# A change to a kernel

A Trainium2 kernel in raw Bass. Each change is traced through the code before it is run; then its result is given, and at the end why.

## The inputs

The reference program's inputs, by name, type and shape:

~~~text
x: float32 [16, 128, 256]
ctx_2048: float32 [16, 128, 256]
mask_Bx1xSxS_fk0: float32 [16, 1, 128, 128]
g_xattn: float32 [2]
g_ffn: float32 [2]
L0_xattn_theta_w: float32 [64, 128]
L0_xattn_theta_b: float32 [64]
L0_xattn_phi_w: float32 [64, 128]
L0_xattn_phi_b: float32 [64]
L0_xattn_g_w: float32 [64, 128]
L0_xattn_g_b: float32 [64]
L0_xattn_ln_gamma: float32 [64, 256]
L0_xattn_ln_beta: float32 [64, 256]
L0_xattn_out_w: float32 [128, 64]
L0_xattn_out_b: float32 [128]
L0_ffn_gate_w: float32 [64, 256]
L0_ffn_w_gate: float32 [64, 256, 176]
L0_ffn_w_up: float32 [64, 256, 176]
L0_ffn_w_down: float32 [64, 176, 256]
L0_ffn_sw_gate: float32 [256, 352]
L0_ffn_sw_up: float32 [256, 352]
L0_ffn_sw_down: float32 [352, 256]
L1_xattn_Wq: float32 [256, 256]
L1_xattn_Wk: float32 [256, 256]
L1_xattn_Wv: float32 [256, 256]
L1_xattn_Wo: float32 [256, 256]
L1_xattn_gate: float32 [1, 32, 1, 1]
L1_ffn_gate_weight: float32 [8, 256]
L1_ffn_w1: float32 [8, 256, 256]
L1_ffn_w2: float32 [8, 256, 256]
~~~

## The kernel

This version passes the check below. Parts that the changes do not touch are left out, as marked.

~~~python
import concourse.bass as bass
from concourse import mybir
from contextlib import ExitStack
import numpy as np
F32 = mybir.dt.float32
BF16 = mybir.dt.bfloat16
U32 = mybir.dt.uint32
I32 = mybir.dt.int32
ACT = mybir.ActivationFunctionType
ALU = mybir.AluOpType
AX = mybir.AxisListType
P = 128
B, S, H = 16, 128, 256
TOK = B * S
HC = H // P
LAT = 64
# ... lines 17 to 22 left out
NH, HD = 32, 8
# ... lines 24 to 26 left out
EPS = 1e-5
# ... lines 28 to 30 left out
W1 = 4
# ... lines 32 to 35 left out
    def one(self):
        self.n += 1
        return 1
# ... lines 39 to 41 left out
def rsqrt(nc, dve, done, count, y, v, half, t):
    vec = nc.vector
    vec.tensor_scalar(t.bitcast(I32), v.bitcast(I32), 1, None, ALU.arith_shift_right).then_inc(done, count.one())
    dve.wait_ge(done, count.n)
    vec.tensor_scalar(y.bitcast(I32), t.bitcast(I32), -1.0, float(RSQRT_MAGIC), ALU.mult, ALU.add).then_inc(done, count.one())
    dve.wait_ge(done, count.n)
    for _ in range(3):
        vec.scalar_tensor_tensor(t, y, -0.5, y, ALU.mult, ALU.mult).then_inc(done, count.one())
        dve.wait_ge(done, count.n)
        vec.tensor_tensor(half, t, v, ALU.mult).then_inc(done, count.one())
        dve.wait_ge(done, count.n)
        vec.scalar_tensor_tensor(y, half, 1.5, y, ALU.add, ALU.mult).then_inc(done, count.one())
        dve.wait_ge(done, count.n)
def build(nc, x, ctx, ctxT, mask, gates, theta_w, theta_b, phi_w, phi_b, g_w, g_b, gamma, beta, out_w, out_b,
# ... lines 56 to 60 left out
    with ExitStack() as whole:
# ... lines 62 to 65 left out
        pb = [whole.enter_context(nc.psum_tensor(f"bank{i}", [P, 512], F32)) for i in range(8)]
        X = sb("X", [P, B, H])
# ... lines 68 to 70 left out
        tanh_g = sb("tanh_g", [P, 4])
# ... lines 72 to 74 left out
        rs_t, rs_h = sb("rs_t", [P, W1]), sb("rs_h", [P, W1])
# ... lines 76 to 82 left out
        dve_done, pool_done = sem("dve_done"), sem("pool_done")
        one_ready = sem("one_ready")
        pe_passed, pool_passed = sem("pe_passed"), sem("pool_passed")
        consts_in, zero_made, zero_out = sem("consts_in"), sem("zero_made"), sem("zero_out")
        tanh_made, hgate_made, shared_in = sem("tanh_made"), sem("hgate_made"), sem("shared_in")
        def which_slots(nc, pool, count, p):
# ... lines 89 to 91 left out
            nc.gpsimd.tensor_scalar(iota_t[:, :], iota_t[:, :], float(P), None, ALU.add).then_inc(pool_done, count.one())
# ... lines 93 to 100 left out
        with ExitStack() as ph:
# ... lines 102 to 104 left out
            thw, phw, gw = (sb(n, [P, LAT], where=ph) for n in ("thw", "phw", "gw"))
            thb, phb = (sb(n, [LAT, 1], where=ph) for n in ("thb", "phb"))
            gb = sb("gb", [P, 2, LAT], where=ph)
            gam, bet = (sb(n, [LAT, H], where=ph) for n in ("gam", "bet"))
            ow, ob = sb("ow", [LAT, P], where=ph), sb("ob", [P, 1], where=ph)
            mean64 = sb("mean64", [LAT, LAT], where=ph)
# ... lines 111 to 115 left out
            wx = [sb(f"wx{p}", [P, H], where=ph) for p in range(2)]
            th = [sb(f"th{p}", [LAT, 2 * H], where=ph) for p in range(W1)]
            gx = [sb(f"gx{p}", [P, 2, LAT], where=ph) for p in range(W1)]
            pr = [sb(f"pr{p}", [P, 2, H], where=ph) for p in range(W1)]
            prT = [sb(f"prT{p}", [P, 2, H], where=ph) for p in range(W1)]
            hh = [sb(f"hh{p}", [LAT, H], where=ph) for p in range(W1)]
# ... lines 122 to 124 left out
            st = sb("st", [P, W1, 6], where=ph)
            mv = sb("mv", [P, W1, 2], where=ph)
            mvv = sb("mvv", [P, W1], where=ph)
            rstd = sb("rstd", [P, W1], where=ph)
            st2 = sb("st2", [LAT, W1, 2], where=ph)
            nmax = sb("nmax", [P, W1, 2], where=ph)
            psm = sb("psm", [P, W1, 2], where=ph)
            rin = sb("rin", [P, W1, 2], where=ph)
            t8 = sb("t8", [P, W1, 8], where=ph)
            i8 = sb("i8", [P, W1, 8], U32, where=ph)
            i8f = sb("i8f", [P, W1, 8], where=ph)
            ex = sb("ex", [P, W1, E1], where=ph)
            eq = sb("eq", [P, 2, K1, E1], where=ph)
            mf = sb("mf", [P, 2, E1], where=ph)
            mb = sb("mb", [P, W1, E1], BF16, where=ph)
# ... lines 140 to 146 stand in the diff
            s = {n: sem(n) for n in names}
            row_out = [sem(f"row_out{p}") for p in range(W1)]
            bank_a = [pb[2 * p] for p in range(W1)]
            bank_b = [pb[2 * p + 1] for p in range(W1)]
            NIT = B // W1
            with nc.Block() as block:
                @block.sync
                def _(sp):
                    def load_batches(it):
                        sp.dma_start(X[:, bass.ds(it * W1, W1), :], x[:, bass.ds(it * W1, W1), :]).then_inc(s["x_in"], 16)
                        sp.dma_start(CX[:, bass.ds(it * W1, W1), :], ctx[:, bass.ds(it * W1, W1), :]).then_inc(s["x_in"], 16)
                    load_batches(0)
                    for dst, src in ((phw, phi_w), (thw, theta_w), (gw, g_w), (thb, theta_b), (phb, phi_b), (idn, ident),
                                     (gam, gamma), (bet, beta), (ow, out_w), (ob, out_b), (upr, upper)):
                        sp.dma_start(dst[:, :], src).then_inc(consts_in, 16)
                    sp.dma_start(gb[:, :, :], g_b.rearrange("(a c l) -> a c l", a=1, c=1).to_broadcast([P, 2, LAT])).then_inc(consts_in, 16)
                    sp.dma_start(tanh_g[:, :], gates.rearrange("(a n) -> a n", a=1).to_broadcast([P, 4])).then_inc(consts_in, 16)
# ... lines 164 to 169 left out
                    def store_rows(it):
                        for p in range(W1):
                            sp.wait_ge(s["row_ready"], it * W1 + p + 1)
                            sp.dma_start(rows1[bass.ds((it * W1 + p) * P, P), :], row[:, p, :]).then_inc(row_out[p], 16)
# ... lines 174 to 193 left out
                def _(pool):
# ... lines 195 to 197 left out
                    pool.wait_ge(pool_done, did.n)
                    gp.iota(iota_c[:, :], [[1, CAP1]], base=0, channel_multiplier=0, allow_small_or_imprecise_dtypes=True).then_inc(pool_done, did.one())
                    pool.wait_ge(pool_done, did.n)
                    gp.iota(iota_t[:, :], [[1, P]], base=0, channel_multiplier=0, allow_small_or_imprecise_dtypes=True).then_inc(pool_done, did.one())
                    pool.wait_ge(pool_done, did.n)
                    gp.memset(mean64[:, :], 1.0 / LAT).then_inc(pool_done, did.one())
                    pool.wait_ge(pool_done, did.n)
                    gp.memset(ones_b[:, :], 1.0).then_inc(pool_done, did.one())
                    pool.wait_ge(pool_done, did.n)
                    pool.sem_inc(zero_made, 1)
                    pool.sem_inc(pool_done, -did.restart())
                @block.scalar
                def _(act):
# ... lines 211 to 216 stand in the diff
                            sc.activation(th[p][:, 0:H], bank_a[p][0:LAT, 0:H], ACT.Identity, bias=phb[:, 0:1])
                            sc.activation(th[p][:, H:2 * H], bank_a[p][0:LAT, H:2 * H], ACT.Identity, bias=thb[:, 0:1]).then_inc(s["pt_sb"], 1)
                        for p in range(W1):
                            act.wait_ge(s["nm_ready"], it * W1 + p + 1)
                            for c in range(2):
# ... lines 222 to 227 stand in the diff
                        for p in range(W1):
                            act.wait_ge(s["hn_ready"], it * W1 + p + 1)
                            sc.activation(hh[p][:, :], hh[p][:, :], ACT.Relu).then_inc(s["h_ready"], 1)
                        for p in range(W1):
                            act.wait_ge(s["xt_ready"], it * W1 + p + 1)
                            sc.activation(xT[p][:, :, :], bank_a[p][:, 0:H], ACT.Copy).then_inc(s["xT_sb"], 1)
                        for p in range(W1):
                            act.wait_ge(s["lnm_ready"], it * W1 + p + 1)
                            sc.activation(ex[:, p, :], bank_b[p][:, 448:512], ACT.Exp, bias=nmax[:, p, 0:1],
                                          accum_out=psm[:, p, 0:1]).then_inc(s["e_ready"], 1)
                        for p in range(W1):
                            act.wait_ge(s["gu_ready"], it * W1 + p + 1)
                            sc.activation(sg[p][:, 0:2, :], bank_a[p][:, 0:256], ACT.Silu)
                            sc.activation(sg[p][0:96, 2, :], bank_a[p][0:96, 256:384], ACT.Silu).then_inc(s["sg_ready"], 1)
# ... lines 242 to 253 stand in the diff
                    dve.wait_ge(dve_done, did.n)
                    v.memset(before[:, 0, :], 0.0).then_inc(dve_done, did.one())
                    dve.wait_ge(dve_done, did.n)
                    for _ in range(W1):
                        dve.sem_inc(s["banks_free"], 1)
                    dve.wait_ge(zero_made, 2)
                    dve.wait_ge(dve_done, did.n)
                    dve.sem_inc(dve_done, -did.restart())
# ... lines 262 to 270 stand in the diff
                    def slots_of(it, p):
                        v.tensor_tensor(G[p][:, :, :], cumc[:, p, :].unsqueeze(2).to_broadcast([P, E1, CAP1]),
                                        iota_c[:, :].unsqueeze(1).to_broadcast([P, E1, CAP1]), ALU.is_le).then_inc(s["G_ready"], 1)
                    def add_slots(it, p):
# ... lines 275 to 311 stand in the diff
                        v.scalar_tensor_tensor(mvv[0:LAT, :], mv[0:LAT, :, 1], EPS, mvv[0:LAT, :], ALU.add, ALU.subtract).then_inc(dve_done, did.one())
                        dve.wait_ge(dve_done, did.n)
                        rsqrt(nc, dve, dve_done, did, rstd[0:LAT, :], mvv[0:LAT, :], rs_h[0:LAT, :], rs_t[0:LAT, :])
                        for p in range(W1):
                            v.scalar_tensor_tensor(hh[p][:, :], bank_a[p][0:LAT, 0:H], mv[0:LAT, p, 0:1], gam[:, :], ALU.subtract, ALU.mult).then_inc(dve_done, did.one())
                            if p:
                                v.scalar_tensor_tensor(hh[p - 1][:, :], hh[p - 1][:, :], rstd[0:LAT, p - 1:p], bet[:, :], ALU.mult, ALU.add).then_inc(s["hn_ready"], 1)
                            dve.wait_ge(dve_done, did.n)
# ... lines 320 to 333 stand in the diff
                                                    ALU.subtract, ALU.mult).then_inc(s["xn2_ready"], 1)
                        for p in range(W1):
                            dve.wait_ge(s["lg_ready"], it * W1 + p + 1)
                            v.tensor_reduce(nmax[:, p, 0:1], bank_b[p][:, 448:512], axis=AX.X, op=ALU.max, negate=True).then_inc(s["lnm_ready"], 1)
                        for p in range(0, W1, 2):
                            two = slice(p, p + 2)
                            dve.wait_ge(s["e_ready"], it * W1 + p + 2)
                            v.reciprocal(rin[:, two, 0], psm[:, two, 0]).then_inc(dve_done, did.one())
                            dve.wait_ge(dve_done, did.n)
                            v.tensor_tensor(ex[:, two, :], ex[:, two, :], rin[:, two, 0:1].to_broadcast([P, 2, E1]), ALU.mult).then_inc(dve_done, did.one())
                            dve.wait_ge(dve_done, did.n)
                            v.max(t8[:, p, :], ex[:, p, :]).then_inc(dve_done, did.one())
                            v.max(t8[:, p + 1, :], ex[:, p + 1, :]).then_inc(dve_done, did.one())
# ... lines 347 to 356 left out
                            v.tensor_reduce(mf[:, :, :], eq[:, :, :, :].rearrange("p q k e -> p q e k"), axis=AX.X, op=ALU.add).then_inc(dve_done, did.one())
# ... lines 358 to 360 left out
                            dve.wait_ge(dve_done, did.n)
                            for q in range(p, p + 2):
                                v.tensor_tensor(before[:, q + 1, :], before[:, q, :], mb[:, q, :], ALU.add).then_inc(dve_done, did.one())
                                dve.wait_ge(dve_done, did.n)
                            dve.sem_inc(s["mb_ready"], 2)
                            dve.sem_inc(s["row_ready"], 2)
                        for p in range(W1):
                            dve.wait_ge(s["sg_ready"], it * W1 + p + 1)
                            v.tensor_tensor(sg[p][:, 0:2, :], sg[p][:, 0:2, :], bank_b[p][:, 0:256].rearrange("p (c t) -> p c t", c=2), ALU.mult).then_inc(dve_done, did.one())
                            v.tensor_tensor(sg[p][0:96, 2, :], sg[p][0:96, 2, :], bank_b[p][0:96, 256:384], ALU.mult).then_inc(dve_done, did.one())
                            dve.wait_ge(dve_done, did.n)
                            dve.sem_inc(s["hs_ready"], 1)
# ... lines 373 to 378 stand in the diff
                            xb = X[:, bass.ds(it * W1 + p, 1), :].rearrange("p a h -> p (a h)")
                            v.scalar_tensor_tensor(xb, bank_a[p][:, 0:H], tanh_g[:, 2:3], xb, ALU.mult, ALU.add).then_inc(dve_done, did.one())
                            dve.wait_ge(dve_done, did.n)
# ... lines 382 to 387 stand in the diff
                    dve.wait_ge(dve_done, did.n)
                    dve.sem_inc(dve_done, -did.restart())
# ... lines 390 to 396 stand in the diff
                    dve.wait_ge(dve_done, did.n)
                    v.tensor_copy(idx1[:, :], idx1f[:, :]).then_inc(dve_done, did.one())
                    dve.wait_ge(dve_done, did.n)
                    dve.wait_ge(dve_done, did.n)
                    dve.sem_inc(dve_done, -did.restart())
                @block.tensor
                def _(pe):
                    t = nc.tensor
                    pe.wait_ge(consts_in, CONSTS1)
                    pe.wait_ge(zero_made, 2)
                    def slots(it, p):
                        pe.wait_ge(s["G_ready"], it * W1 + p + 1)
                        gf = G[p][:, :, :].rearrange("p e c -> p (e c)")
                        for j in range(SLOTS1 // P):
                            last = t.matmul(bank_b[p][:, 384 + j:385 + j], gf[:, j * P:(j + 1) * P], ones_b[:, 0:1], start=True, stop=True)
                        last.then_inc(s["ix_ready"], 1)
                    with pe.Fori(0, NIT) as it:
                        for p in range(W1):
                            pe.wait_ge(s["banks_free"], it * W1 + p + 1)
                            pe.wait_ge(s["xn_ready"], it * W1 + p + 1)
                            t.matmul(bank_a[p][0:LAT, 0:H], phw[:, :], xn[p][:, :], start=True, stop=True)
                            t.matmul(bank_a[p][0:LAT, H:2 * H], thw[:, :], CX[:, bass.ds(it * W1 + p, 1), :].rearrange("p a h -> p (a h)"),
                                     start=True, stop=True).then_inc(s["pt_ready"], 1)
                            for c in range(2):
                                last = t.matmul(bank_b[p][:, c * LAT:(c + 1) * LAT], xn[p][:, c * P:(c + 1) * P], gw[:, :], start=True, stop=True)
                            last.then_inc(s["gxp_ready"], 1)
                        for p in range(W1):
                            pe.wait_ge(s["pt_sb"], it * W1 + p + 1)
                            for c in range(2):
# ... lines 426 to 434 stand in the diff
                                    last = t.transpose(bank_b[p][:, c * H + tc * P:c * H + (tc + 1) * P], pr[p][:, tc, c * P:(c + 1) * P], idn[:, :])
                            last.then_inc(s["ptr_ready"], 1)
                        for p in range(W1):
                            pe.wait_ge(s["prT_sb"], it * W1 + p + 1)
# ... lines 439 to 448 stand in the diff
                        for p in range(W1):
                            pe.wait_ge(s["xn2_ready"], it * W1 + p + 1)
                            for c in range(HC):
                                last = t.transpose(bank_a[p][:, c * P:(c + 1) * P], row[:, p, c * P:(c + 1) * P], idn[:, :])
                            last.then_inc(s["xt_ready"], 1)
                        pe.wait_ge(shared_in, 16 * 4)
                        for p in range(W1):
                            pe.wait_ge(s["xT_sb"], it * W1 + p + 1)
                            for c in range(HC):
                                last = t.matmul(bank_b[p][:, 448:512], xT[p][:, c, :], g1w[:, c, :], start=c == 0, stop=c == HC - 1)
                            last.then_inc(s["lg_ready"], 1)
                        for k, banks in enumerate((bank_a, bank_b)):
# ... lines 461 to 469 left out
                        for p in range(W1):
                            pe.wait_ge(s["hs_ready"], it * W1 + p + 1)
                            pe.wait_ge(s["mb_ready"], it * W1 + p + 1)
                            t.matmul(bank_b[p][:, 448:512], upr[:, :], mb[:, p, :], start=True, stop=False)
                            t.matmul(bank_b[p][:, 448:512], ones_b[:, :], before[:, p, :], start=False, stop=True).then_inc(s["cum_ready"], 1)
                            for j, (o, m) in enumerate(ISC):
                                last = t.matmul(bank_a[p][:, 0:H], sg[p][0:m, j, :], sdn[0:m, j, :], start=j == 0, stop=j == 2)
# ... lines 477 to 480 left out
        with ExitStack() as ph:
# ... lines 482 to 500 left out
            with nc.Block() as block:
                @block.sync
                def _(sp):
                    sp.dma_start(qrt[:, :], quarter).then_inc(consts_in, 16)
                    with sp.Fori(1, NIT) as it:
                        for r in range(R2):
                            sp.wait_ge(s["ug_ready"], (it - 1) * R2 + r + 1)
                            sp.dma_start(wgu_sb[r][:, :, :, :], w_gu[:, bass.ds((it * R2 + r) * 4, 4), :, :]).then_inc(experts_in[r], 16)
                            sp.wait_ge(s["y_ready"], (it - 1) * R2 + r + 1)
                            sp.dma_start(wd_sb[r][:, :, :, :], w_d[:, bass.ds((it * R2 + r) * 4, 4), :, :]).then_inc(down_in[r], 16)
                @block.gpsimd
                def _(pool):
# ... lines 513 to 515 left out
                    with pool.Fori(0, NIT) as it:
                        for r in range(R2):
                            pool.wait_ge(s["slots_free"], it * R2 + r + 1)
                            gp.tensor_copy(idxc[r][:, :], idx1[:, bass.ds(it * R2 + r, 1)]).then_inc(pool_done, did.one())
                            pool.wait_ge(pool_done, did.n)
                            pool.indirect_dma_start(xs[r][:, :], None, rows1, bass.IndirectOffsetOnAxis(ap=idxc[r][:, :], axis=0),
# ... lines 522 to 529 left out
                def _(act):
                    sc = nc.scalar
                    def rows(n, q):
                        act.wait_ge(s["st_ready"], n)
                        sc.activation(xsT[q][:, :, :], pb[q][:, 0:H], ACT.Copy).then_inc(s["xsT_sb"], 1)
                    def gates(n, q):
                        act.wait_ge(s["ug_ready"], n)
                        sc.activation(hm[q][:, :], pb[2 + q][:, 0:I1], ACT.Silu).then_inc(s["silu_ready"], 1)
                    def step(it, r, has1, has2):
# ... lines 539 to 542 left out
                        sc.activation(hT[q][:, :, :], pb[4 + q][0:I1H, 0:2 * P], ACT.Copy).then_inc(s["hT_sb"], 1)
# ... lines 544 to 550 left out
                def _(dve):
# ... lines 552 to 555 left out
                    def hidden(j, r, loads):
                        q = r % 2
                        dve.wait_ge(slots_in[r], loads)
                        v.tensor_tensor(w4[:, q, :], xs[r][:, bass.ds(H + j * 4, 4)], qrt[:, :], ALU.mult).then_inc(dve_done, did.one())
                        dve.wait_ge(dve_done, did.n)
                        v.tensor_reduce(ws[:, q:q + 1], w4[:, q, :], axis=AX.X, op=ALU.add).then_inc(dve_done, did.one())
# ... lines 562 to 565 left out
                    def step(it, r, has1, has2):
# ... lines 567 to 573 left out
                        part = [parts[:, bass.ds(j, 1), k, :].rearrange("p a h -> p (a h)") for k in range(3)]
# ... lines 575 to 633 left out
        with ExitStack() as ph:
# ... lines 635 to 652 left out
            pr = [sb(f"pc{i}", [P, 4, P], where=ph) for i in range(3)] + [sb("pc3", [P, 4, P], where=ph)]
# ... lines 654 to 663 left out
            st = sb("stc", [P, 2, 6], where=ph)
            mv = sb("mvc", [P, 2, 2], where=ph)
            mvv, rstd = sb("mvvc", [P, 2], where=ph), sb("rstdc", [P, 2], where=ph)
# ... lines 667 to 673 left out
            names = ["comb_ready", "comb_taken", "xc_ready", "xcT_ready", "xcT_sb", "qk_ready", "qk_sb", "ka_ready",
# ... lines 675 to 678 left out
                     "sc_ready", "nm_ready", "p_ready", "tr_ready", "evac_main", "evac_ad", "pv_done",
# ... lines 680 to 692 left out
            with nc.Block() as block:
                @block.sync
                def _(sp):
                    for dst, src in ((wq, wqkv), (wo_sb, wo), (g2w, gate2_w)):
                        sp.dma_start(dst[:, :, :], src).then_inc(consts_in, 16)
                    for dst, src in ((cosv, cos), (sinv, sin), (grp, group)):
                        sp.dma_start(dst[:, :], src).then_inc(consts_in, 16)
# ... lines 700 to 702 left out
                    def load(b, p):
                        sp.wait_ge(s["cin_free"], b + 1)
                        sp.dma_start(cT[p][:, :, :], ctxT[bass.ds(b, 1), :, :, :].rearrange("a p c t -> p (a c) t")).then_inc(ctx_in[p], 16)
                        sp.dma_start(mk[p][:, :], mask[bass.ds(b, 1), :, :].rearrange("a p k -> p (a k)")).then_inc(ctx_in[p], 16)
# ... lines 707 to 726 left out
                def _(pool):
# ... lines 728 to 739 left out
                    def rope(b):
# ... lines 741 to 749 left out
                        gp.tensor_tensor(q4, q4, r4, ALU.add).then_inc(pool_done, did.one())
# ... lines 751 to 765 left out
                    def scatter(b, p):
                        pool.wait_ge(s["sl_ready"], b + 1)
                        pool.sem_inc(pool_passed, 1)
                        pool.indirect_dma_start(rows2, bass.IndirectOffsetOnAxis(ap=sl[p][:, :], axis=0), xn4[p][:, :], None,
# ... lines 770 to 802 left out
                def _(act):
                    sc = nc.scalar
                    act.wait_ge(consts_in, CONSTS3)
                    sc.activation(hg[:, :], hg[:, :], ACT.Tanh).then_inc(hgate_made, 1)
                    act.wait_ge(s["buffers_made"], 1)
                    def hook(k, b, p, has1, end1, end2):
                        if end2 and k == 2:
                            act.wait_ge(s["x4T_ready"], b - 1)
                            sc.activation(x4T[:, :, :], mb_[:, 0:H], ACT.Copy).then_inc(s["x4T_sb"], 1)
                        if end2 and k == 5:
                            act.wait_ge(s["ln_ready"], b - 1)
                            sc.activation(e8[:, :], c8[:, :], ACT.Exp, bias=sm[:, 0:1], accum_out=sm[:, 1:2]).then_inc(s["e8_ready"], 1)
                        if k == 6 and (has1 or end2):
                            act.wait_ge(s["xcT_ready"], b + 2)
                            lo, hi = 0 if has1 else H, H + E2 if end2 else H
                            last = sc.activation(xT[:, lo:hi], mb_[:, lo:hi], ACT.Copy)
                            last.then_inc(s["xcT_sb"], 1)
                        if has1 and k == 7:
                            act.wait_ge(s["qk_ready"], b + 2)
                            sc.activation(qk[:, :, :, :], mb_[:, :], ACT.Copy).then_inc(s["qk_sb"], 1)
                        if has1 and k == 8:
                            act.wait_ge(s["ka_ready"], b + 2)
                            sc.activation(ak[:, :], mb_[:, 0:H], ACT.Copy)
                            sc.activation(vv[1 - p][1][:, :, 0:HD], mb_[:, H:2 * H].rearrange("p (h d) -> p h d", d=HD), ACT.Copy).then_inc(s["ka_sb"], 1)
                        if has1 and k == 9:
                            act.wait_ge(s["v_ready"], b + 2)
                            sc.activation(vv[1 - p][0][:, :, 0:HD], mb_[:, 0:H].rearrange("p (h d) -> p h d", d=HD), ACT.Copy)
                            sc.activation(kT[:, 1, :, :], mb_[:, H:2 * H], ACT.Copy).then_inc(s["v_sb"], 1)
                        if has1 and k == 10:
                            act.wait_ge(s["qkT_ready"], b + 2)
                            sc.activation(qT[1 - p][:, :, :], mb_[:, 0:H], ACT.Copy, scale=float(HD) ** -0.5)
                            sc.activation(kT[:, 0, :, :], mb_[:, H:2 * H], ACT.Copy).then_inc(s["qkT_sb"], 1)
                        if end1 and k == 11:
                            act.wait_ge(s["aT_ready"], b)
                            sc.activation(atT[:, :, :], mb_[:, 0:H], ACT.Copy).then_inc(s["aT_sb"], 1)
                    def evacuate(b, w):
                        if w < NM:
                            act.wait_ge(s["tr_ready"], b * U + w + 1)
                            sc.activation(prT[w % 2][:, :, :], trp[:, :], ACT.Copy).then_inc(s["evac_main"], 1)
                    def outputs(b, w):
                        act.wait_ge(s["ot_ready"], b * 4 + w // 4 + 1)
                        sc.activation(ots[w // 4 % 2][:, :, :], otb[w // 4 % 2][:, :], ACT.Copy).then_inc(s["ot_sb"], 1)
                    def turn(b, p, has1, end1, end2, first=False):
                        for u in range(U):
# ... lines 847 to 854 left out
                            for h in range(4):
                                last = sc.activation(pr[u % 4][:, h, :], score[u % 4][:, h * P:(h + 1) * P], ACT.Exp, bias=nm[:, u % 4, h:h + 1])
                            last.then_inc(s["p_ready"], 1)
# ... lines 858 to 875 left out
                def _(dve):
# ... lines 877 to 882 left out
                    def batch(b):
                        return X[:, bass.ds(b, 1), :].rearrange("p a h -> p (a h)")
                    def normalise(i, a, done, count, dst, src):
                        dve.wait_ge(done, count.n)
                        y, w, t, half = rstd[:, a:a + 1], mvv[:, a:a + 1], rs_t[:, a:a + 1], rs_h[:, a:a + 1]
                        if i == 0:
                            v.bn_stats(st[:, a, :], src).then_inc(done, count.one())
                        if i == 1:
                            v.bn_aggr(mv[:, a, :], st[:, a, :]).then_inc(done, count.one())
                        if i == 2:
                            v.tensor_scalar(w, mv[:, a, 1:2], EPS, None, ALU.add).then_inc(done, count.one())
                        if i == 3:
                            v.tensor_scalar(t.bitcast(I32), w.bitcast(I32), 1, None, ALU.arith_shift_right).then_inc(done, count.one())
                        if i == 4:
                            v.tensor_scalar(y.bitcast(I32), t.bitcast(I32), -1.0, float(RSQRT_MAGIC), ALU.mult, ALU.add).then_inc(done, count.one())
# ... lines 898 to 901 left out
                        if i in (7, 10, 13):
                            v.scalar_tensor_tensor(y, half, 1.5, y, ALU.add, ALU.mult).then_inc(done, count.one())
                        if i == 14:
                            v.tensor_scalar(dst, src, mv[:, a, 0:1], y, ALU.subtract, ALU.mult).then_inc(done, count.one())
                    def combined(b, slot):
                        if slot == 4:
                            dve.wait_ge(s["comb_ready"], b + 1)
                            v.scalar_tensor_tensor(batch(b), mb_[:, 0:H], tanh_g[:, 2:3], batch(b), ALU.mult, ALU.add).then_inc(s["norm_done"], norm.one())
# ... lines 910 to 921 left out
                    def attended(b, slot):
                        if slot == 18:
                            dve.wait_ge(s["o_taken"], b * 4 + 4)
                            v.reciprocal(rr[:, :, :], oa[:, :, :, HD]).then_inc(s["att_done"], att.one())
# ... lines 926 to 932 left out
                        if slot == 25:
                            dve.wait_ge(s["att_done"], att.n)
                            v.tensor_tensor(at[:, :, :], at[:, :, :], at2[:, :, :], ALU.add).then_inc(s["att_done"], att.one())
                            dve.wait_ge(s["att_done"], att.n)
                            dve.sem_inc(s["at_ready"], 1)
                    def projected(b, slot):
                        if slot == 40:
                            dve.wait_ge(s["wo_ready"], b + 1)
                            v.scalar_tensor_tensor(batch(b), mb_[:, 0:H], tanh_g[:, 1:2], batch(b), ALU.mult, ALU.add).then_inc(s["end_done"], end.one())
# ... lines 942 to 945 left out
                    def routed(b, p, slot):
# ... lines 947 to 973 left out
                        if slot == 18:
                            dve.wait_ge(s["e8_ready"], b + 1)
                            v.reciprocal(sm[:, 3:4], sm[:, 1:2]).then_inc(s["end_done"], end.one())
# ... lines 977 to 979 left out
                        if slot == 21:
                            dve.wait_ge(s["xcT_sb"], b + 4)
                            v.tensor_tensor(n8[:, :], xT[:, H:H + E2], m8[:, :], ALU.mult).then_inc(s["end_done"], end.one())
                            v.tensor_tensor(before2[:, :], before2[:, :], m8b[:, :], ALU.add).then_inc(s["end_done"], end.one())
                        if slot == 23:
                            dve.wait_ge(s["end_done"], end.n)
                            v.tensor_reduce(sm[:, 4:5], pe8[:, :], axis=AX.X, op=ALU.add).then_inc(s["end_done"], end.one())
                            v.tensor_reduce(sm[:, 5:6], n8[:, :], axis=AX.X, op=ALU.add).then_inc(s["end_done"], end.one())
                        if slot == 24:
                            dve.wait_ge(s["end_done"], end.n)
                            v.tensor_scalar(sm[:, 6:7], sm[:, 5:6], float(CAP2), None, ALU.is_le).then_inc(s["end_done"], end.one())
                            v.scalar_tensor_tensor(sm[:, 8:9], sm[:, 2:3], float(CAP2), sm[:, 5:6], ALU.mult, ALU.add).then_inc(s["end_done"], end.one())
                        if slot == 26:
                            dve.wait_ge(s["end_done"], end.n)
                            v.tensor_tensor(wt2[:, bass.ds(b, 1)], sm[:, 4:5], sm[:, 6:7], ALU.mult).then_inc(s["end_done"], end.one())
                            v.tensor_scalar(sm[:, 7:8], sm[:, 6:7], -SKIP, SKIP - 1.0, ALU.mult, ALU.add).then_inc(s["end_done"], end.one())
                        if slot == 27:
                            dve.wait_ge(s["end_done"], end.n)
                            v.tensor_tensor(sm[:, 8:9], sm[:, 8:9], sm[:, 7:8], ALU.add).then_inc(s["end_done"], end.one())
                        if slot == 28:
                            dve.wait_ge(s["end_done"], end.n)
                            v.tensor_copy(sl[p][:, :], sm[:, 8:9]).then_inc(s["end_done"], end.one())
                            v.tensor_scalar(slot_g[:, bass.ds(b, 1)], sm[:, 8:9], float(SLOTS2), None, ALU.min).then_inc(s["end_done"], end.one())
# ... lines 1003 to 1022 left out
                    def turn(b, p, loads, has1, end1, end2, first=False):
                        dve.wait_ge(dve_done, did.n)
                        for u in range(U):
                            dve.wait_ge(s["sc_ready"], b * U + u + 1)
                            sp4 = score[u % 4][:, :].rearrange("p (h t) -> p h t", h=4)
                            if u < NM:
                                v.tensor_tensor(sp4, sp4, mk[p][:, :].unsqueeze(1).to_broadcast([P, 4, P]), ALU.add).then_inc(dve_done, did.one())
                                small(3 * u, b, p, loads, has1, end1, end2)
                                dve.wait_ge(dve_done, did.n)
                            if u >= 4 or not first:
                                dve.wait_ge(s["p_ready"], b * U + u - 3)
                            v.tensor_reduce(nm[:, u % 4, :], sp4, axis=AX.X, op=ALU.max, negate=True).then_inc(s["nm_ready"], 1)
# ... lines 1035 to 1077 left out
                def _(pe):
# ... lines 1079 to 1087 left out
                    def hook(k, b, p, loads, has1, has2, end1, end2):
# ... lines 1089 to 1130 left out
                        if has1 and k == 10:
                            pe.wait_ge(s["v_sb"], b + 2)
                            pe.wait_ge(s["rope_ready"], b + 2)
                            for a in range(2):
                                for c in range(HC):
                                    src = qk[:, a, c * (NH // 2):(c + 1) * (NH // 2), :].rearrange("p h d -> p (h d)")
                                    last = t.transpose(mb_[:, a * H + c * P:a * H + (c + 1) * P], src, idn[:, :])
# ... lines 1138 to 1160 left out
                    def transposes(b, w, first=False):
                        pe.wait_ge(s["p_ready"], b * U + w + 1)
# ... lines 1163 to 1168 left out
                        for h in range(4):
                            last = t.transpose(trp[:, h * P:(h + 1) * P], pr[w % 4][:, h, :], idn[:, :])
# ... lines 1171 to 1188 left out
                    def turn(b, p, loads, spread, has1, has2, end1, end2, first=False):
                        pe.wait_ge(kd_in[p], spread)
                        for u in range(U):
                            if u >= 4 or not first:
                                pe.wait_ge(s["p_ready"], b * U + u - 3)
# ... lines 1194 to 1233 left out
        NY = 8
        with ExitStack() as ph:
# ... lines 1236 to 1248 left out
            with nc.Block() as block:
                @block.sync
                def _(sp):
                    with sp.Fori(0, E2 // 2 - 1) as it:
                        for q in range(2):
                            e = it * 2 + q + 2
                            sp.wait_ge(s["h_ready"], it * 2 + q + 1)
                            sp.dma_start(w1s[q][:, :, :], w1[:, bass.ds(e, 1), :, :].rearrange("p a c n -> p (a c) n")).then_inc(w1_in[q], 16)
                            sp.wait_ge(s["y_ready"], it * 2 + q + 1)
                            sp.dma_start(w2s[q][:, :, :], w2[:, bass.ds(e, 1), :, :].rearrange("p a c n -> p (a c) n")).then_inc(w2_in[q], 16)
                @block.scalar
                def _(act):
                    sc = nc.scalar
                    for q in range(2):
                        act.sem_inc(y_out[q], 32)
                    with act.Fori(0, E2 // 2) as it:
                        for q in range(2):
                            n = it * 2 + q + 1
                            act.wait_ge(s["h_ready"], n)
                            for m in range(HC):
                                last = sc.activation(mid[q][:, m, :], pb[2 + 2 * q + m][:, 0:CAP2], ACT.Gelu)
                            last.then_inc(s["h_sb"], 1)
                            act.wait_ge(s["y_sb"], n + 1)
                            act.dma_start(youts[bass.ds((it * 2 + q) * CAP2, 2 * P), :].rearrange("(c p) n -> p c n", p=P), ye[q][:, 0:2, :]).then_inc(y_out[q], 16)
                            act.dma_start(youts[bass.ds((it * 2 + q) * CAP2 + 2 * P, 64), :], ye[q][0:64, 2, :]).then_inc(y_out[q], 16)
                    with act.Fori(0, B // 2) as it:
                        act.wait_ge(s["res_ready"], it * 2 + 2)
                        act.dma_start(out[:, bass.ds(it * 2, 2), :], X[:, bass.ds(it * 2, 2), :]).then_inc(res_out, 16)
                    act.wait_ge(res_out, 16 * (B // 2))
                @block.gpsimd
                def _(pool):
                    gp, did = nc.gpsimd, Count()
                    def load_rows(e, q):
                        pool.dma_start(xe[q][:, 0:2, :], rows2[bass.ds(e * CAP2, 2 * P), :].rearrange("(c p) n -> p c n", p=P)).then_inc(rows_in[q], 16)
                        pool.dma_start(xe[q][0:64, 2, :], rows2[bass.ds(e * CAP2 + 2 * P, 64), :]).then_inc(rows_in[q], 16)
# ... lines 1284 to 1292 left out
                    with pool.Fori(0, B // NY) as it:
                        for q in range(NY):
                            pool.wait_ge(s["yg_free"], it * NY + q + 1)
                            gp.tensor_copy(sgc[q][:, :], slot_g[:, bass.ds(it * NY + q, 1)]).then_inc(pool_done, did.one())
                            pool.wait_ge(pool_done, did.n)
                            pool.indirect_dma_start(yg[q][:, :], None, youts, bass.IndirectOffsetOnAxis(ap=sgc[q][:, :], axis=0),
# ... lines 1299 to 1302 left out
                def _(dve):
# ... lines 1304 to 1307 left out
                    v.tensor_scalar(wt2g[:, :], wt2[:, :], tanh_g[:, 3:4], None, ALU.mult).then_inc(dve_done, did.one())
# ... lines 1309 to 1328 left out
                    with dve.Fori(0, B // NY) as it:
                        for q in range(NY):
                            dve.wait_ge(yg_in[q], it * 16 + 16)
                            xb = X[:, bass.ds(it * NY + q, 1), :].rearrange("p a h -> p (a h)")
                            v.scalar_tensor_tensor(xb, yg[q][:, :], wt2g[:, bass.ds(it * NY + q, 1)], xb, ALU.mult, ALU.add).then_inc(s["res_ready"], 1)
# ... lines 1334 to 1422 left out
~~~

## The check

Each version is built for the chip and then run in the instruction-level simulator with its race detector on. The run must end, and the outputs must be finite and agree with the reference within bounds. A version can fail by a data race, a semaphore race, a deadlock, NaN or inf, wrong values, a read of memory that it has not written, or a refusal by the build. The simulator fills memory that was never written with NaN and refuses most reads of bytes that still belong to an earlier tile.

## Change 1, to the kernel above

~~~diff
--- before.py
+++ after.py
@@ -140,7 +140,7 @@
             before = sb("before", [P, W1 + 1, E1], BF16, where=ph)
             cumc = sb("cumc", [P, W1, E1], BF16, where=ph)
             names = ["x_in", "xn_ready", "pt_ready", "gxp_ready", "pt_sb", "gx_sb", "sc_ready", "nm_ready",
-                     "p_ready", "pn_ready", "ptr_ready", "prT_sb", "tx_ready", "st2_ready", "mu_ready",
+                     "p_ready", "rin_ready", "pn_ready", "ptr_ready", "prT_sb", "tx_ready", "st2_ready", "mu_ready",
                      "hn_ready", "h_ready", "w_ready", "xn2_ready", "xt_ready", "xT_sb", "lg_ready", "gu_ready",
                      "lnm_ready", "e_ready", "mb_ready", "cum_ready", "G_ready", "ix_ready", "sg_ready",
                      "hs_ready", "dn_ready", "banks_free", "row_ready"]
@@ -211,6 +211,11 @@
                     sc = nc.scalar
                     act.wait_ge(consts_in, CONSTS1)
                     sc.activation(tanh_g[:, :], tanh_g[:, :], ACT.Tanh).then_inc(tanh_made, 1)
+                    def over_sum(it, p):
+                        act.wait_ge(s["rin_ready"], it * W1 + p + 1)
+                        for c in range(2):
+                            last = sc.activation(pr[p][:, c, :], pr[p][:, c, :], ACT.Copy, scale=rin[:, p, c:c + 1])
+                        last.then_inc(s["pn_ready"], 1)
                     with act.Fori(0, NIT) as it:
                         for p in range(W1):
                             act.wait_ge(s["pt_ready"], it * W1 + p + 1)
@@ -222,6 +227,9 @@
                                 last = sc.activation(pr[p][:, c, :], bank_a[p][:, c * H:(c + 1) * H], ACT.Exp,
                                                      bias=nmax[:, p, c:c + 1], accum_out=psm[:, p, c:c + 1])
                             last.then_inc(s["p_ready"], 1)
+                            if p:
+                                over_sum(it, p - 1)
+                        over_sum(it, W1 - 1)
                         for p in range(W1):
                             act.wait_ge(s["ptr_ready"], it * W1 + p + 1)
                             sc.activation(prT[p][:, :, :], bank_b[p][:, :], ACT.Copy).then_inc(s["prT_sb"], 1)
@@ -242,12 +250,14 @@
                 @block.vector
                 def _(dve):
                     v, did = nc.vector, Count()
-                    def norm_stats(src, p):
-                        v.bn_stats(st[:, p, :], src).then_inc(dve_done, did.one())
-                        dve.wait_ge(dve_done, did.n)
-                        v.bn_aggr(mv[:, p, :], st[:, p, :]).then_inc(dve_done, did.one())
-                        dve.wait_ge(dve_done, did.n)
-                        v.tensor_scalar(mvv[:, p:p + 1], mv[:, p, 1:2], EPS, None, ALU.add).then_inc(dve_done, did.one())
+                    def variances():
+                        dve.wait_ge(dve_done, did.n)
+                        for p in range(W1):
+                            v.bn_aggr(mv[:, p, :], st[:, p, :]).then_inc(dve_done, did.one())
+                        dve.wait_ge(dve_done, did.n)
+                        v.tensor_scalar(mvv[:, :], mv[:, :, 1], EPS, None, ALU.add).then_inc(dve_done, did.one())
+                        dve.wait_ge(dve_done, did.n)
+                        rsqrt(nc, dve, dve_done, did, rstd[:, :], mvv[:, :], rs_h[:, :], rs_t[:, :])
                     v.memset(idx1f[:, :], 0.0).then_inc(dve_done, did.one())
                     dve.wait_ge(dve_done, did.n)
                     v.memset(cumc[:, :, :], 2.0 * CAP1).then_inc(dve_done, did.one())
@@ -262,9 +272,8 @@
                     def norm_x(it):
                         dve.wait_ge(s["x_in"], it * 32 + 32)
                         for p in range(W1):
-                            norm_stats(X[:, bass.ds(it * W1 + p, 1), :], p)
-                        dve.wait_ge(dve_done, did.n)
-                        rsqrt(nc, dve, dve_done, did, rstd[:, :], mvv[:, :], rs_h[:, :], rs_t[:, :])
+                            v.bn_stats(st[:, p, :], X[:, bass.ds(it * W1 + p, 1), :]).then_inc(dve_done, did.one())
+                        variances()
                         for p in range(W1):
                             v.tensor_scalar(xn[p][:, :], X[:, bass.ds(it * W1 + p, 1), :], mv[:, p, 0:1], rstd[:, p:p + 1],
                                             ALU.subtract, ALU.mult).then_inc(s["xn_ready"], 1)
@@ -275,37 +284,36 @@
                         dve.wait_ge(s["ix_ready"], it * W1 + p + 1)
                         dve.wait_ge(dve_done, did.n)
                         v.tensor_tensor(idx1f[:, :], idx1f[:, :], bank_b[p][:, 384:400], ALU.add).then_inc(dve_done, did.one())
+                    def gated(it, p):
+                        xb = X[:, bass.ds(it * W1 + p, 1), :].rearrange("p a h -> p (a h)")
+                        v.scalar_tensor_tensor(xb, wx[p % 2][:, :], tanh_g[:, 0:1], xb, ALU.mult, ALU.add).then_inc(dve_done, did.one())
                     def step(it, more):
                         for p in range(W1):
                             dve.wait_ge(s["gxp_ready"], it * W1 + p + 1)
                             v.tensor_tensor(gx[p][:, :, :], bank_b[p][:, 0:2 * LAT].rearrange("p (c l) -> p c l", c=2), gb[:, :, :], ALU.add).then_inc(s["gx_sb"], 1)
-                            slots_of(it, p)
+                            if p >= 2:
+                                slots_of(it, p)
                         for p in range(W1):
                             dve.wait_ge(s["sc_ready"], it * W1 + p + 1)
                             v.tensor_reduce(nmax[:, p, :], bank_a[p][:, :].rearrange("p (c t) -> p c t", c=2), axis=AX.X, op=ALU.max, negate=True).then_inc(s["nm_ready"], 1)
                             add_slots(it, p)
                         for p in range(W1):
                             dve.wait_ge(s["p_ready"], it * W1 + p + 1)
-                            v.reciprocal(rin[:, p, :], psm[:, p, :]).then_inc(dve_done, did.one())
-                            dve.wait_ge(dve_done, did.n)
-                            for c in range(2):
-                                v.tensor_scalar(pr[p][:, c, :], pr[p][:, c, :], rin[:, p, c:c + 1], None, ALU.mult).then_inc(dve_done, did.one())
-                            dve.wait_ge(dve_done, did.n)
-                            dve.sem_inc(s["pn_ready"], 1)
+                            v.reciprocal(rin[:, p, :], psm[:, p, :]).then_inc(s["rin_ready"], 1)
                         if more:
                             norm_x(it + 1)
                         for p in range(W1):
                             dve.wait_ge(s["tx_ready"], it * W1 + p + 1)
                             v.bn_stats(st[0:LAT, p, :], bank_a[p][0:LAT, 0:H]).then_inc(dve_done, did.one())
-                            dve.wait_ge(dve_done, did.n)
+                        dve.wait_ge(dve_done, did.n)
+                        for p in range(W1):
                             v.bn_aggr(st2[:, p, :], st[0:LAT, p, :]).then_inc(dve_done, did.one())
-                            dve.wait_ge(dve_done, did.n)
-                            v.scalar_tensor_tensor(st2[:, p, 1:2], st2[:, p, 0:1], st2[:, p, 0:1], st2[:, p, 1:2], ALU.mult, ALU.add).then_inc(dve_done, did.one())
-                            dve.wait_ge(dve_done, did.n)
-                            dve.sem_inc(s["st2_ready"], 1)
-                        for p in range(W1):
-                            dve.wait_ge(s["mu_ready"], it * W1 + p + 1)
-                            v.tensor_copy(mv[0:LAT, p, :], bank_a[p][0:LAT, H:H + 2]).then_inc(dve_done, did.one())
+                        dve.wait_ge(dve_done, did.n)
+                        v.tensor_tensor(mvv[0:LAT, :], st2[:, :, 0], st2[:, :, 0], ALU.mult).then_inc(dve_done, did.one())
+                        dve.wait_ge(dve_done, did.n)
+                        v.tensor_tensor(st2[:, :, 1], mvv[0:LAT, :], st2[:, :, 1], ALU.add).then_inc(s["st2_ready"], 1)
+                        dve.wait_ge(s["mu_ready"], it + 1)
+                        v.tensor_copy(mv[0:LAT, :, :], bank_b[0][0:LAT, 0:2 * W1].rearrange("p (w t) -> p w t", t=2)).then_inc(dve_done, did.one())
                         dve.wait_ge(dve_done, did.n)
                         v.tensor_tensor(mvv[0:LAT, :], mv[0:LAT, :, 0], mv[0:LAT, :, 0], ALU.mult).then_inc(dve_done, did.one())
                         dve.wait_ge(dve_done, did.n)
@@ -320,14 +328,15 @@
                         v.scalar_tensor_tensor(hh[W1 - 1][:, :], hh[W1 - 1][:, :], rstd[0:LAT, W1 - 1:W1], bet[:, :], ALU.mult, ALU.add).then_inc(s["hn_ready"], 1)
                         for p in range(W1):
                             dve.wait_ge(s["w_ready"], it * W1 + p + 1)
-                            xb = X[:, bass.ds(it * W1 + p, 1), :]
                             v.scalar_tensor_tensor(wx[p % 2][:, :], bank_b[p][:, 0:H], ob[:, 0:1], CX[:, bass.ds(it * W1 + p, 1), :].rearrange("p a h -> p (a h)"), ALU.add, ALU.add).then_inc(dve_done, did.one())
+                            if p:
+                                gated(it, p - 1)
                             dve.wait_ge(dve_done, did.n)
-                            v.scalar_tensor_tensor(xb.rearrange("p a h -> p (a h)"), wx[p % 2][:, :], tanh_g[:, 0:1], xb.rearrange("p a h -> p (a h)"), ALU.mult, ALU.add).then_inc(dve_done, did.one())
-                            dve.wait_ge(dve_done, did.n)
-                            norm_stats(xb, p)
-                        dve.wait_ge(dve_done, did.n)
-                        rsqrt(nc, dve, dve_done, did, rstd[:, :], mvv[:, :], rs_h[:, :], rs_t[:, :])
+                        gated(it, W1 - 1)
+                        dve.wait_ge(dve_done, did.n)
+                        for p in range(W1):
+                            v.bn_stats(st[:, p, :], X[:, bass.ds(it * W1 + p, 1), :]).then_inc(dve_done, did.one())
+                        variances()
                         for p in range(W1):
                             dve.wait_ge(row_out[p], it * 16 + 16)
                             v.tensor_scalar(row[:, p, 0:H], X[:, bass.ds(it * W1 + p, 1), :], mv[:, p, 0:1], rstd[:, p:p + 1],
@@ -373,6 +382,9 @@
                         for p in range(W1):
                             dve.wait_ge(s["cum_ready"], it * W1 + p + 1)
                             v.tensor_scalar(cumc[:, p, :], bank_b[p][:, 448:512], 2.0 * CAP1, None, ALU.min).then_inc(dve_done, did.one())
+                            if 1 <= p <= 2:
+                                dve.wait_ge(dve_done, did.n)
+                                slots_of(it + 1, p - 1)
                         v.tensor_copy(before[:, 0, :], before[:, W1, :]).then_inc(dve_done, did.one())
                         for p in range(W1):
                             dve.wait_ge(s["dn_ready"], it * W1 + p + 1)
@@ -382,6 +394,8 @@
                             dve.sem_inc(s["banks_free"], 1)
                         dve.wait_ge(dve_done, did.n)
                         dve.sem_inc(dve_done, -did.restart())
+                    for p in range(2):
+                        slots_of(0, p)
                     norm_x(0)
                     dve.wait_ge(tanh_made, 1)
                     dve.wait_ge(consts_in, CONSTS1)
@@ -390,7 +404,7 @@
                     with dve.Fori(0, NIT - 1) as it:
                         step(it, True)
                     step(NIT - 1, False)
-                    for p in range(W1):
+                    for p in range(2, W1):
                         slots_of(NIT, p)
                     for p in range(W1):
                         add_slots(NIT, p)
@@ -426,9 +440,9 @@
                                 last = t.matmul(bank_a[p][:, c * H:(c + 1) * H], th[p][:, H + c * P:H + (c + 1) * P], th[p][:, 0:H], start=True, stop=True)
                             last.then_inc(s["sc_ready"], 1)
                         for p in range(W1):
+                            pe.wait_ge(s["gx_sb"], it * W1 + p + 1)
                             slots(it, p)
                         for p in range(W1):
-                            pe.wait_ge(s["gx_sb"], it * W1 + p + 1)
                             pe.wait_ge(s["pn_ready"], it * W1 + p + 1)
                             for c in range(2):
                                 for tc in range(2):
@@ -439,10 +453,9 @@
                             for c in range(2):
                                 last = t.matmul(bank_a[p][0:LAT, 0:H], gx[p][:, c, :], prT[p][:, c, :], start=c == 0, stop=c == 1)
                             last.then_inc(s["tx_ready"], 1)
-                        for p in range(W1):
-                            pe.wait_ge(s["st2_ready"], it * W1 + p + 1)
-                            pe.sem_inc(pe_passed, 1)
-                            t.matmul(bank_a[p][0:LAT, H:H + 2], mean64[:, :], st2[:, p, :], start=True, stop=True).then_inc(s["mu_ready"], 1)
+                        pe.wait_ge(s["st2_ready"], it + 1)
+                        pe.sem_inc(pe_passed, 1)
+                        t.matmul(bank_b[0][0:LAT, 0:2 * W1], mean64[:, :], st2[:, :, :].rearrange("p w t -> p (w t)"), start=True, stop=True).then_inc(s["mu_ready"], 1)
                         for p in range(W1):
                             pe.wait_ge(s["h_ready"], it * W1 + p + 1)
                             t.matmul(bank_b[p][:, 0:H], ow[:, :], hh[p][:, :], start=True, stop=True).then_inc(s["w_ready"], 1)
~~~

### Trace

1. The diff, in order:
   - `names` gains `rin_ready`.
   - ACT gains `over_sum`, which scales `pr[p]` in place by `rin` and increments `pn_ready`. It is called for p-1 after the Exps of p, and once more for the last p.
   - `norm_stats` becomes `variances()`: `st`, `mv`, `mvv`, `rstd` handled four at a time.
   - `norm_x` uses it.
   - `gated` is new (`wx`, X). `slots_of` in `step` runs only for p >= 2. DVE drops its multiplies of `pr`.
   - `st2_ready` and `mu_ready` go to one per trip, and the mean moves from `bank_a[p]` columns 256:258 to `bank_b[0]` columns 0:8.
   - The `wx` loop is skewed by one.
   - The `cumc` loop calls `slots_of(it + 1, p - 1)` at p = 1, 2. There is a prologue for p = 0, 1 and a tail for p = 2, 3.
   - On PE, the `gx_sb` wait moves before `slots`, and there is one mean matmul.

2. `over_sum` operands. `ACT.Copy, scale=rin[:, p, c:c + 1]` is a [128,1] fp32 pointer in SBUF. The Trainium skill's ScalarE page lets scale be a per-partition pointer operand, and input and output are both SBUF. Legal.

3. Does ACT read `pr[p]` before its own Exp has landed, or `rin` too early? The second Exp increments `p_ready`; DVE waits `p_ready` >= it*4+p+1, then `v.reciprocal(rin[:, p, :], psm[:, p, :]).then_inc(s["rin_ready"], 1)`; ACT waits `rin_ready` to the same count. The first Exp carries no increment, but the ScalarE queue is strict FIFO in the skill's PSUM page, and DVE's read of `psm` for c = 0 already depended on that. Both RAWs are covered.

4. Reuse of `rin` and `psm`. The router's `v.reciprocal(rin[:, two, 0], ...)` waits for `e_ready`, made by ACT Exps queued behind `over_sum`. The next trip's first reciprocal waits for a new `p_ready`, also behind it. The router Exp overwrites `psm[:, p, 0:1]` only after `lnm_ready`, and ACT has already waited for the `rin_ready` of the reciprocal that read it. Closed.

5. Does removing DVE's `dve_done` wait before `pn_ready` expose `add_slots`, which reads `bank_b[p][:, 384:400]` while PE transposes over the whole bank? All four `add_slots` precede reciprocal 0 on DVE. `add_slots` p+1 also waits for the `dve_done` of p. The last, p = 3, is followed by four reciprocals on a strict-FIFO engine. PE reaches the bank by `rin_ready`, then ACT, then `pn_ready`; bank 3's path goes through reciprocal 3, three instructions behind. Ordered by the queue.

6. Is there a cycle between ACT, DVE and PE? ACT after Exp 1 waits for `rin_ready` 1; DVE gives it after all four `nm_ready` and four `ix_ready`. `nm_ready` needs `sc_ready` from `pt_sb`, which ACT gave earlier. `ix_ready` needs `gx_sb` and `G_ready`, both earlier on DVE. No return edge to ACT's waiting point.

7. `G_ready` by hand. Prologue: two increments, values 1, 2. Step 0, p = 2, 3: values 3, 4. End of step 0: 5, 6, for (1,0) and (1,1). Step 1: 7, 8. In step 3 the p = 2, 3 calls give 15, 16; its end gives 17, 18; the tail gives 19, 20. PE wants it*4+p+1, in the same order. The counts agree.

8. `G` contents. At p = 1, `cumc[:, 1, :]` is issued, the wait on `did.n` follows, and `slots_of(it + 1, 0)` reads `cumc[:, 0, :]`. At p = 2 it reads slice 1. Slices 2 and 3 are read after the step's closing wait. The prologue reads `cumc` after its memset's wait, and `iota_c` after `dve.wait_ge(zero_made, 2)`, both printed above it. PE's previous read of `G[0]` is over, since `add_slots(it, 0)` waited for `ix_ready`. Values equal the old ones.

9. Early `G_ready` lets PE start `slots(it, 0)` while DVE reads `bank_b[0][:, 0:128]` into `gx`. Formerly DVE order prevented it. Now `pe.wait_ge(s["gx_sb"], it * W1 + p + 1)` stands before `slots(it, p)`, for the same p and bank. For the final `slots(NIT, 0)` the PE code is left out, but its G arrives only after `cumc[0]` has finished reading `bank_b[0]`; `sg` was read before `hs_ready`, on which PE waited. Bank 1 is alike through p = 2.

10. The mean in `bank_b[0][0:LAT, 0:2 * W1]`. Shapes: weights [64,64], moving [64,8], output [64,8], then viewed [64,4,2] into `mv[0:LAT, :, :]`. Does ACT still read bank 1? PE has waited for all four `prT_sb` in the tx loop, so the copy out is done. The next write, `ow` into `bank_b[0]`, waits for `h_ready`, which follows DVE's copy of the means. `start=True` clears bits in a bank with no open group. Safe.

11. Counts: PE waits `st2_ready` >= it+1, and DVE increments once, on the final add. DVE waits `mu_ready` >= it+1 against one increment. `pe_passed` falls from four to one per trip; no printed line waits on it, and any other use is left out.

12. Arithmetic: `mvv[0:LAT]` = mean squared, waited; `st2[:, :, 1]` = that plus variance. `bn_aggr` of all p is waited first. `mvv` from `norm_x(it + 1)` was already consumed by `rsqrt`, whose last step waits. `mvv` is rewritten only after `mu_ready`. Same value as before.

13. `variances`: wait, four aggregates, wait, one add of EPS over [128,4], wait, `rsqrt`. Each RAW has a wait, and `rsqrt` ends in one before `rstd` is used.

14. The skewed gate. p = 1 writes `wx[1]` while `gated(0)` reads `wx[0]`, waited at p = 0. p = 2 rewrites `wx[0]` after p = 1's wait covered `gated(0)`. p = 3 treats `wx[1]` likewise. `gated(3)` follows the wait of p = 3, and a wait precedes `bn_stats` of X. `tanh_g` is covered by `tanh_made`. No stale read.

15. `dve_done`: every new increment goes through `did.one()`, and the closing wait and `-did.restart()` remain at the end of the step. `G_ready` and `rin_ready` are outside that count.

16. No fault was found. The riskiest new access is `slots` into a bank that DVE still reads for `gx`; the moved `gx_sb` wait closes it. The shared mean bank is closed by the four `prT_sb` waits. The remaining doubt is the left-out lines. The forecast is a pass.

Verdict before the run: it passes the check (chance of passing: 88 in 100).

### Result

The version passed the check.

## Why change 1 passed

A near version failed with a data race:

~~~text
PsumBankConflict: PSUM bank conflict (core 0): PE WRITE(bank1) and the earlier DVE READ(bank1) both use PSUM bank 1, partitions 0-31, and nothing orders them: the earlier instruction is DVE instruction #30 and engine PE is only synchronized with DVE instructions through #29.
Prior Instruction I-384 : DVE TensorTensor wait:S[gxp_ready]>=R[DVE_tmp_381] out=[dt.float32@gx0_set:[[128, 128], [1, 128]]] in=[dt.float32@bank1_set:[[512, 128], [1, 128]], dt.float32@gb_set:[[128, 128], [1, 128]]] op=AluOpType.add  update:S[gx_sb]++1
[cut]
~~~

From that version to this one:

~~~diff
--- before.py
+++ after.py
@@ -441,7 +441,7 @@
                             last.then_inc(s["sc_ready"], 1)
                         for p in range(W1):
+                            pe.wait_ge(s["gx_sb"], it * W1 + p + 1)
                             slots(it, p)
                         for p in range(W1):
-                            pe.wait_ge(s["gx_sb"], it * W1 + p + 1)
                             pe.wait_ge(s["pn_ready"], it * W1 + p + 1)
                             for c in range(2):
~~~

The change takes `slots_of` for p = 0 and 1 out of the loop that fills `gx` and issues it earlier, in a prologue or at the end of the previous step. `G_ready` for those p therefore no longer implies that DVE has finished `v.tensor_tensor(gx[p][:, :, :], bank_b[p][:, 0:2 * LAT]...`. PE's `slots` writes columns from 384 of the same bank. Different columns do not help: the message and the Trainium skill's PSUM page both judge by bank and partitions.

What holds it is `pe.wait_ge(s["gx_sb"], it * W1 + p + 1)` directly before `slots(it, p)`. In the old kernel, DVE's queue order protected the pair: `slots_of(it, p)` followed the `gx` add, so waiting for `G_ready` covered it.

The near version has that wait one loop later. Its message names the DVE add from `bank1` into `gx0`, updating `gx_sb`, as instruction #30, with PE synchronized only through #29. `bank1` is `bank_b[0]`. The PE instruction is cut from the message; it is likely the first `slots` matmul for p = 0. The same exposure for p = 1 follows from the code but is not run.

On a chip. No chip run of this version is shown, and a pass in the simulator leaves that open.

The trace in hindsight. The forecast was right. Step 9 decided it: it saw that early `G_ready` drops the old order and closed the gap with the moved `gx_sb` wait, the pair that the near run reports. One count in step 5 is off: "three instructions behind" should be four, since after `add_slots(it, 3)` DVE issues reciprocals 0, 1, 2 and 3; the ordering argument stands. The counts in step 7 recompute to 20. Steps 9 and 11 rested partly on left-out lines, the PE code for `slots(NIT, 0)` and any other use of `pe_passed` there might be; the pass settles both for the simulator.

To carry over. When a producer's signal is moved earlier in its engine's queue, list the other accesses to the consumer's PSUM bank that the old signal position also covered, and check that each is still covered by some wait before the consumer's first write, even where the columns differ.
